# A change to a kernel

A Trainium2 kernel in raw Bass. Each change is traced through the code before it is run; then its result is given, and at the end why.

## The kernel

This version passes the check below. Parts that the changes do not touch are left out, as marked.

~~~python
from contextlib import ExitStack
import numpy as np
import concourse.bass as bass
import concourse.mybir as mybir
from concourse.alu_op_type import AluOpType as ALU
F32 = mybir.dt.float32
BF16 = mybir.dt.bfloat16
I32 = mybir.dt.int32
U32 = mybir.dt.uint32
ACT = mybir.ActivationFunctionType
AX = mybir.AxisListType
P = 128
B, S, D = 16, 128, 256
# ... lines 14 to 71 left out
    def sb(name, shape, dt=F32):
        return ctx.enter_context(nc.sbuf_tensor(f"{stage}_{name}", shape, dt))
# ... lines 74 to 83 left out
def prepare_weights(nc, d, t, ps):
    ctx = ExitStack()
    with ctx:
        sb, sem = open_tensors(nc, ctx, "prepare")
# ... lines 88 to 153 left out
        turns += [(t["mask_q"][:, a, k * P:(k + 1) * P], t["mask_t"][:, k, a * P:(a + 1) * P])
# ... lines 155 to 197 left out
        def _(dve):
# ... lines 199 to 252 left out
            dve.tensor_scalar(t["mask_q"][:, :, :], mask_int[:, :, :], 0, MASKED, ALU.is_equal, ALU.mult).then_inc(rest_made, 1)
# ... lines 254 to 357 left out
    return mm
def weigh_shared(pe, out, probs, values, first):
    at, a = first // SHARED, first // GROUP % 2
    for k in range(2):
        for j in range(GROUP):
            mm = pe.matmul(out[j * 32:(j + 1) * 32, at * D:(at + 1) * D], values[:, 2 * k + at, a, j, :], probs[j][:, k * D:(k + 1) * D],
                           start=(a == 0 and k == 0), stop=(a == 1 and k == 1), skip_group_check=True)
    return mm
def reduce_maxima(dve, att, negmax, bank, n):
    by_group = negmax.rearrange("p (a g) -> p g a", a=2)
    if att.causal:
        return dve.tensor_reduce(by_group[:, 2 * n:2 * n + 2, :], bank[:, :].rearrange("p (g j t) -> p g j t", j=2, t=P),
                                 AX.X, ALU.max, negate=True)
    return dve.tensor_reduce(negmax[:, 2 * n:2 * n + 2], bank[:, :].rearrange("p (m t) -> p m t", t=D), AX.X, ALU.max, negate=True)
def split_maxima(dve, att, negmax, two):
    parts = two[:, 0:4 * att.groups].rearrange("p (a r g) -> p r a g" if att.causal else "p (r g a) -> p r g a", a=2, r=2)
    full = negmax.rearrange("p (a g) -> p a g" if att.causal else "p (g a) -> p g a", a=2)
    dve.tensor_copy(parts[:, 0], full)
    dve.drain()
    return dve.tensor_tensor(parts[:, 1], full, parts[:, 0], ALU.subtract)
def moments(dve, x, stats):
    dve.drain()
    dve.bn_stats(stats[:, 0:6], x)
    dve.drain()
    dve.bn_aggr(stats[:, 6:8], stats[:, 0:6])
    dve.drain()
    return dve.tensor_scalar(stats[:, 8:9], stats[:, 7:8], EPS, None, ALU.add)
def row_scales(dve, x, q):
    dve.tensor_reduce(q[:, 1:2], x, AX.X, ALU.max, apply_absolute_value=True)
    dve.drain()
    dve.tensor_scalar(q[:, 1:2], q[:, 1:2], 1e-5, None, ALU.max)
    dve.drain()
    dve.reciprocal(q[:, 2:3], q[:, 1:2])
    dve.tensor_scalar(q[:, 0:1], q[:, 1:2], 1.0 / 127.0, None, ALU.mult)
    dve.drain()
    dve.tensor_scalar(q[:, 2:3], q[:, 2:3], 127.0, None, ALU.mult)
    dve.drain()
def round_rows(dve, x, q, whole, rounded):
    dve.tensor_scalar(whole, x, q[:, 2:3], ROUND, ALU.mult, ALU.add)
    dve.drain()
    return dve.tensor_scalar(rounded, whole, ROUND, None, ALU.subtract)
class Slots:
    def __init__(self, window):
        self.window = window
    def batch_at(self, slot, offset):
        b, rest = divmod(slot - offset, self.window)
        return b if rest == 0 and 0 <= b < B else None
    def before(self, slot, offset):
        return min(B, max(0, -(-(slot - offset) // self.window)))
    def lane(self, own, cross, own_banks, cross_banks):
        return Lane(self.window, own, cross, own_banks, cross_banks)
class Lane:
    def __init__(self, window, own, cross, own_banks, cross_banks):
        offsets = [r + n for r, m in cross for n in range(m)]
        assert len(offsets) == cross_banks
        at = sorted([(window * b + own + n, "own", b, n) for b in range(B) for n in range(own_banks)] +
                    [(window * b + r, "cross", b, n) for b in range(B) for n, r in enumerate(offsets)])
        self.place = {(kind, b, n): i for i, (_, kind, b, n) in enumerate(at)}
        self.slot = {s: (kind, b, n) for s, kind, b, n in at}
        assert len(self.slot) == len(at)
    def index(self, kind, b, n):
        return self.place[kind, b, n]
    def group(self, kind, b, n):
        i = self.place[kind, b, n]
        assert i % GROUP == 0
        return i // GROUP
def first_layer_attentions(nc, d, t, ps):
    ctx = ExitStack()
    with ctx:
        sb, sem = open_tensors(nc, ctx, "first")
        x0 = [sb(f"x0_{u}", [P, D]) for u in range(3)]
        kv = [sb(f"kv_{u}", [P, D]) for u in range(3)]
        x1 = [sb(f"x1_{u}", [P, D]) for u in range(4)]
        x2 = [sb(f"x2_{u}", [P, D]) for u in range(2)]
        whole, xq = sb("whole", [P, D]), sb("xq", [P, D], BF16)
        xq_t = sb("xq_t", [P, KT, P], BF16)
        qs, s4 = sb("qs", [P, 4]), sb("s4", [P, 4])
        qk = sb("qk", [P, 2 * D])
        full_a, rest_a, parts_a = sb("full_a", [P, 2 * D]), sb("rest_a", [P, 2 * D]), sb("parts_a", [P, 3, 2 * D], BF16)
        cosd, sind, full_x, rest_x = ([sb(f"{n}_{side}", [P, D]) for side in "qk"] for n in ("cosd", "sind", "full_x", "rest_x"))
# ... lines 438 to 444 stand in the diff
        rden_a = sb("rden_a", [P, 16])
        out_at = sb("out_at", [P, 512])
        heads_a, oq, whole_o, oq_t = sb("heads_a", [P, D]), sb("oq", [P, D], BF16), sb("whole_o", [P, D]), sb("oq_t", [P, KT, P], BF16)
        qo = sb("qo", [P, 4])
        heads_x = sb("heads_x", [P, XG // SHARED * D])
        sums, recips = sb("sums", [P, 32]), sb("recips", [P, 32])
        sum_a, sum_x = sb("sum_a", [P, D]), sb("sum_x", [P, D])
        stats_a, stats_x = sb("stats_a", [P, 10]), sb("stats_x", [P, 10])
        x2_t = sb("x2_t", [P, KT, P])
        bank_a, work, out_x, small_bank = ps[0], ps[1], ps[4], ps[5]
        score_bank, key_bank = ps[2:4], ps[6:8]
        stack_a, row_a, x2_stored = ([sem(f"{n}_{u}") for u in range(2)] for n in ("stack_a_arrived", "maxrows_a_arrived", "x2_stored"))
        x0_loaded, kv_loaded, stack_q, stack_k, row_x = (
            [sem(f"{n}_{u}") for u in range(3)] for n in ("x0_loaded", "kv_loaded", "stack_q_arrived", "stack_k_arrived", "maxrows_x_arrived"))
        scales_made = sem("scales_made")
        xq_made, xq_turned, xq_copied = sem("xq_made"), sem("xq_turned"), sem("xq_copied")
        qk_made, qk_copied, v_made, v_copied = sem("qk_made"), sem("qk_copied"), sem("v_made"), sem("v_copied")
        qk_turned, full_a_made, parts_a_made = sem("qk_turned"), sem("full_a_made"), sem("parts_a_made")
        scored, reduced = sem("scored"), sem("reduced")
        negmax_a_made, negmax_a_turned, rows_a_made = sem("negmax_a_made"), sem("negmax_a_turned"), sem("rows_a_made")
        negmax_x_made, negmax_x_turned, rows_x_made = sem("negmax_x_made"), sem("negmax_x_turned"), sem("rows_x_made")
        key_scored, probs_made, probs_used = sem("key_scored"), sem("probs_made"), sem("probs_used")
        oq_made, oq_turned, oq_copied, o_made, sum_a_made = sem("oq_made"), sem("oq_turned"), sem("oq_copied"), sem("o_made"), sem("sum_a_made")
        var_a_made, rstd_a_made, var_x_made, rstd_x_made = sem("var_a_made"), sem("rstd_a_made"), sem("var_x_made"), sem("rstd_x_made")
        x1_made, x2_made = sem("x1_made"), sem("x2_made")
        xq_rot_made, xk_rot_made, q_rotated, k_rotated, parts_q_made, parts_k_made = (
            sem(n) for n in ("xq_rot_made", "xk_rot_made", "q_rotated", "k_rotated", "parts_q_made", "parts_k_made"))
        xv_made, xv_copied = sem("xv_made"), sem("xv_copied")
        out_copied, out_turned, sums_spread = sem("out_copied"), sem("out_turned"), sem("sums_spread")
        sums_laid, recips_made, recips_laid = sem("sums_laid"), sem("recips_made"), sem("recips_laid")
        out_x_copied, heads_x_made, y_made, sum_x_made = sem("out_x_copied"), sem("heads_x_made"), sem("y_made"), sem("sum_x_made")
        x2_turned, x2_t_copied, logits_made, logits_kept = (sem(n) for n in ("x2_turned", "x2_t_copied", "logits_made", "logits_kept"))
        block = ctx.enter_context(nc.Block())
        slots = Slots(20)
        OWN_SCORES, CROSS_SCORES, OWN_KEYS, CROSS_KEYS = 0, ((44, 16),), 11, ((67, 4), (75, 12))
        LOAD_ROWS, ROW_SCALES, ROUND_ROWS, TURN_ROWS, COPY_ROWS, MAKE_QK, SCALE_QK, MAKE_V, COPY_V, TURN_QK, COPY_QK = -31, -26, -24, -18, -18, -16, -16, -14, -13, -12, -12
        SPLIT_SELF, STACK_FIRST, STACK_SECOND, STACK_THIRD = -10, -9, -8, -7
        OWN_TWO, TURN_OWN_MAXIMA, OWN_ROWS, OWN_VALUES, COPY_OUT, TURN_OUT, OWN_HEADS, HEAD_SCALES, ROUND_HEADS = 3, 5, 5, 16, 17, 19, 21, 23, 24
        TURN_HEADS, COPY_HEADS, MAKE_O, OWN_SUM, ROOT_A, OWN_END = 26, 26, 28, 29, 29, 31
        LOAD_CONTEXT, MAKE_CROSS_K, ROTATE_K, SPLIT_KEYS, STACK_KEYS = 5, 14, 15, 16, 27
        MAKE_CROSS_Q, ROTATE_Q, SPLIT_QUERIES, STACK_QUERIES = 33, 33, 34, 36
        MAKE_CROSS_V, COPY_CROSS_V, CROSS_TWO, TURN_CROSS_MAXIMA, CROSS_ROWS = 57, 57, 59, 61, 61
        CROSS_VALUES = (72, 80, 84, 88)
        COPY_CROSS_OUT, CROSS_RECIPS, LAY_RECIPS, SPREAD_SUMS, CROSS_HEADS, MAKE_Y, CROSS_SUM, ROOT_X, CROSS_END = 89, 92, 93, 96, 97, 99, 100, 101, 105
        STORE_ROWS, TURN_X2, COPY_X2, MAKE_LOGITS, KEEP_LOGITS = 106, 107, 107, 109, 110
        query_lane = slots.lane(OWN_SCORES, CROSS_SCORES, SELF0.banks, CROSS0.banks)
        key_lane = slots.lane(OWN_KEYS, CROSS_KEYS, SELF0.banks, CROSS0.banks)
        SLOTS = range(LOAD_ROWS, slots.window * (B - 1) + KEEP_LOGITS + 1)
        SIDE = 16 * len(TERMS)
        @block.sync
        def _(sp):
            def load_rows(b):
                if b >= 3:
                    sp.wait_ge(sum_a_made, b - 2)
                sp.dma_start(x0[b % 3][:, :], d["x"][b].rearrange("(h c) e -> c h e", c=YC)).then_inc(x0_loaded[b % 3], 16)
            def load_context(b):
                if b >= 3:
                    sp.wait_ge(xv_made, b - 2)
                sp.dma_start(kv[b % 3][:, :], d["ctx_2048"][b].rearrange("(h c) e -> c h e", c=YC)).then_inc(kv_loaded[b % 3], 16)
            def stack_self(b, part):
                sp.wait_ge(parts_a_made, 3 * b + part + 1)
                if part == 0 and b >= 2:
                    sp.wait_ge(key_scored, key_lane.index("own", b - 2, SELF0.banks - 1) + 1)
                stack_part(sp, SELF0, t["stack_self0"][b % 2], parts_a, part, stack_a[b % 2])
            def stack_cross(b, side):
                if b >= 3:
                    sp.wait_ge(key_scored, key_lane.index("cross", b - 3, CROSS0.banks - 1) + 1)
                stack_side(sp, CROSS0, t["stack_cross0"][b % 3], parts_x[side], (parts_q_made, parts_k_made)[side], b, side,
                           (stack_q, stack_k)[side][b % 3])
            def store_rows(b):
                sp.wait_ge(x2_made, b + 1)
                sp.dma_start(d["x_mid"][b], x2[b % 2][:, :]).then_inc(x2_stored[b % 2], 16)
            for s in SLOTS:
                if (b := slots.batch_at(s, LOAD_ROWS)) is not None:
                    load_rows(b)
                if (b := slots.batch_at(s, LOAD_CONTEXT)) is not None:
                    load_context(b)
                if (b := slots.batch_at(s, STACK_QUERIES)) is not None:
                    stack_cross(b, 0)
                if (b := slots.batch_at(s, STACK_FIRST)) is not None:
# ... lines 525 to 536 left out
        def _(pe):
# ... lines 538 to 565 left out
            def own_scores(b, n):
# ... lines 567 to 571 left out
                query_scores(pe, SELF0, score_bank[i % 2], t["stack_self0"][b % 2], n, ident16[:, :], t["causal_q"][:, :]).then_inc(scored, 1)
            def cross_scores(b, n):
# ... lines 574 to 579 left out
                query_scores(pe, CROSS0, score_bank[i % 2], t["stack_cross0"][b % 3], n, ident16[:, :], None).then_inc(scored, 1)
# ... lines 581 to 792 left out
                act.wait_ge(rows_x_made, b + 1)
                lay_maxima(act, CROSS0, t["stack_cross0"][b % 3], rows_x, row_x[b % 3])
            def copy_cross_out(b):
                act.wait_ge(probs_used, key_lane.group("cross", b, 3 * GROUP) + 1)
                if b >= 1:
                    act.wait_ge(y_made, b)
                act.activation(heads_x[:, :], out_x[:, :], ACT.Copy).then_inc(out_x_copied, 1)
                if b >= 1:
                    act.wait_ge(recips_made, b)
                act.wait_ge(out_x_copied, b + 1)
                act.dma_start(sums[:, :], heads_x[XC:P:16, :]).then_inc(sums_laid, 16)
            def lay_recips(b):
                act.wait_ge(recips_made, b + 1)
                act.dma_start(heads_x[XC:P:16, :], recips[:, :]).then_inc(recips_laid, 16)
            def copy_x2(b):
                act.wait_ge(x2_turned, b + 1)
                act.activation(x2_t[:, :, :].rearrange("p a q -> p (a q)"), small_bank[:, 0:D], ACT.Copy).then_inc(x2_t_copied, 1)
            for s in SLOTS:
                kind, b, n = key_lane.slot.get(s, (None, 0, 0))
                if kind is not None:
                    exponential(kind, b, n)
                if (b := slots.batch_at(s, OWN_ROWS)) is not None:
                    own_rows(b)
                if (b := slots.batch_at(s, CROSS_ROWS)) is not None:
                    cross_rows(b)
                if (b := slots.batch_at(s, COPY_CROSS_OUT)) is not None:
                    copy_cross_out(b)
                if (b := slots.batch_at(s, LAY_RECIPS)) is not None:
                    lay_recips(b)
                if (b := slots.batch_at(s, COPY_OUT)) is not None:
                    copy_out(b)
                if (b := slots.batch_at(s, COPY_HEADS)) is not None:
                    copy_heads(b)
                if (b := slots.batch_at(s, COPY_X2)) is not None:
                    copy_x2(b)
                if (b := slots.batch_at(s, COPY_ROWS)) is not None:
                    copy_rows(b)
                if (b := slots.batch_at(s, SCALE_QK)) is not None:
                    scale_qk(b)
                if (b := slots.batch_at(s, COPY_QK)) is not None:
                    copy_qk(b)
                if (b := slots.batch_at(s, COPY_CROSS_V)) is not None:
                    copy_cross_v(b)
        @block.gpsimd
        def _(pool):
            def split_self(b):
                if b >= 1:
                    pool.wait_ge(stack_a[(b - 1) % 2], SELF0.moves * ((b - 1) // 2 + 1))
                pool.wait_ge(full_a_made, b + 1)
                split_parts(pool, full_a[:, :], rest_a[:, :], parts_a, t["ones_bf"][:, 0:1], parts_a_made)
            def split_cross(b, side):
                stacked = (stack_q, stack_k)[side]
                if b >= 1:
                    pool.wait_ge(stacked[(b - 1) % 3], SIDE * ((b - 1) // 3 + 1))
                pool.wait_ge((q_rotated, k_rotated)[side], b + 1)
                pool.tensor_tensor(full_x[side][:, :], cosd[side][:, :], sind[side][:, :], ALU.add)
                pool.drain()
                split_parts(pool, full_x[side][:, :], rest_x[side][:, :], parts_x[side], t["ones_bf"][:, 0:1], (parts_q_made, parts_k_made)[side])
            def root(stats, var, rstd, b):
                pool.wait_ge(var, b + 1)
                pool.tensor_tensor(stats[:, 9:10], stats[:, 8:9], t["minus_half"][:, :], ALU.pow).then_inc(rstd, 1)
            for s in SLOTS:
                if (b := slots.batch_at(s, ROOT_A)) is not None:
                    root(stats_a, var_a_made, rstd_a_made, b)
                if (b := slots.batch_at(s, ROOT_X)) is not None:
                    root(stats_x, var_x_made, rstd_x_made, b)
                if (b := slots.batch_at(s, SPLIT_QUERIES)) is not None:
                    split_cross(b, 0)
                if (b := slots.batch_at(s, SPLIT_SELF)) is not None:
                    split_self(b)
                if (b := slots.batch_at(s, SPLIT_KEYS)) is not None:
                    split_cross(b, 1)
        @block.vector
        def _(dve):
            def row_scales_of(b):
                dve.wait_ge(x0_loaded[b % 3], 16 * (b // 3 + 1))
                if b >= 1:
                    dve.wait_ge(qk_copied, 2 * b)
                row_scales(dve, x0[b % 3][:, :], qs)
                dve.tensor_scalar(s4[:, :], t["mw4"][:, :], qs[:, 0:1], None, ALU.mult).then_inc(scales_made, 1)
# ... lines 873 to 878 stand in the diff
                    dve.wait_ge(probs_used, key_lane.group("own", b - 2, 0) + 1)
                dve.wait_ge(v_made, b + 1)
                dve.tensor_scalar(t["v_self0"][b % 2][:, :, 0:DH], work[:, 0:D].rearrange("p (h c) -> p h c", c=DH), s4[:, 2:3], None, ALU.mult)\
                    .then_inc(v_copied, 1)
            def own_maximum(b, n):
                i = query_lane.index("own", b, n)
                dve.wait_ge(scored, i + 1)
                reduce_maxima(dve, SELF0, negmax_a[:, :], score_bank[i % 2], n).then_inc(reduced, 1)
            def cross_maximum(b, n):
# ... lines 888 to 894 stand in the diff
                if b >= 1:
                    dve.wait_ge(negmax_a_turned, b)
                dve.drain()
                split_maxima(dve, SELF0, negmax_a[:, :], two_a).then_inc(negmax_a_made, 1)
            def cross_two(b):
                if b >= 1:
                    dve.wait_ge(negmax_x_turned, b)
                dve.drain()
                split_maxima(dve, CROSS0, negmax_x[:, :], two_x).then_inc(negmax_x_made, 1)
            def own_heads(b):
                by_bank = bank_a[:, :].rearrange("p (g j c) -> p j g c", j=2, c=32)
                sums_a = rden_a[:, :].rearrange("p (j g) -> p j g", j=2)
                dve.wait_ge(out_turned, b + 1)
                dve.reciprocal(sums_a, by_bank[:, :, :, DH])
                dve.drain()
# ... lines 910 to 920 stand in the diff
                dve.scalar_tensor_tensor(sum_a[:, :], bank_a[:, 0:D], qo[:, 3:4], x0[b % 3][:, :], ALU.mult, ALU.add).then_inc(sum_a_made, 1)
                moments(dve, sum_a[:, :], stats_a).then_inc(var_a_made, 1)
            def own_end(b):
                if b >= 4:
                    dve.wait_ge(xq_rot_made, b - 3)
                dve.wait_ge(rstd_a_made, b + 1)
                dve.tensor_scalar(x1[b % 4][:, :], sum_a[:, :], stats_a[:, 6:7], stats_a[:, 9:10], ALU.subtract, ALU.mult).then_inc(x1_made, 1)
            def rotate(b, side):
                dve.wait_ge((xq_rot_made, xk_rot_made)[side], b + 1)
                if b >= 1:
                    dve.wait_ge((parts_q_made, parts_k_made)[side], 3 * b - 2)
                dve.scalar_tensor_tensor(cosd[side][:, :], work[:, 0:D], t["bqk"][:, side:side + 1], t["cos"][:, :], ALU.add, ALU.mult)
                dve.scalar_tensor_tensor(sind[side][:, :], work[:, D:2 * D], t["bqk_rot"][:, side:side + 1], t["sin"][:, :], ALU.add, ALU.mult)\
                    .then_inc((q_rotated, k_rotated)[side], 1)
            def cross_recips(b):
                dve.wait_ge(sums_laid, 16 * (b + 1))
                if b >= 1:
                    dve.wait_ge(recips_laid, 16 * b)
                dve.reciprocal(recips[:, :], sums[:, :]).then_inc(recips_made, 1)
            def cross_heads(b):
                dve.wait_ge(sums_spread, b + 1)
                dve.tensor_tensor(heads_x[:, :], heads_x[:, :], small_bank[:, :], ALU.mult).then_inc(heads_x_made, 1)
            def cross_sum(b):
                dve.wait_ge(y_made, b + 1)
                dve.scalar_tensor_tensor(sum_x[:, :], small_bank[:, 0:D], t["bo"][:, 0:1], x1[b % 4][:, :], ALU.add, ALU.add).then_inc(sum_x_made, 1)
                moments(dve, sum_x[:, :], stats_x).then_inc(var_x_made, 1)
            def cross_end(b):
                if b >= 2:
                    dve.wait_ge(x2_stored[b % 2], 16 * (b // 2))
                    dve.wait_ge(x2_turned, b - 1)
                dve.wait_ge(rstd_x_made, b + 1)
                dve.tensor_scalar(x2[b % 2][:, :], sum_x[:, :], stats_x[:, 6:7], stats_x[:, 9:10], ALU.subtract, ALU.mult).then_inc(x2_made, 1)
            def keep_logits(b):
                dve.wait_ge(logits_made, b + 1)
                dve.tensor_tensor(t["logits"][:, b, :], small_bank[:, 0:NE], t["bg"][:, :], ALU.add).then_inc(logits_kept, 1)
            for two in (two_a, two_x):
                dve.memset(two[:, :], 0.0)
            dve.drain()
            for s in SLOTS:
                kind, b, n = query_lane.slot.get(s, (None, 0, 0))
                if kind == "own":
                    own_maximum(b, n)
                if kind == "cross":
                    cross_maximum(b, n)
                if (b := slots.batch_at(s, OWN_TWO)) is not None:
                    own_two(b)
                if (b := slots.batch_at(s, CROSS_TWO)) is not None:
                    cross_two(b)
                if (b := slots.batch_at(s, CROSS_RECIPS)) is not None:
                    cross_recips(b)
                if (b := slots.batch_at(s, CROSS_HEADS)) is not None:
                    cross_heads(b)
                if (b := slots.batch_at(s, CROSS_SUM)) is not None:
                    cross_sum(b)
                if (b := slots.batch_at(s, OWN_HEADS)) is not None:
                    own_heads(b)
                if (b := slots.batch_at(s, HEAD_SCALES)) is not None:
                    head_scales(b)
                if (b := slots.batch_at(s, ROUND_HEADS)) is not None:
                    round_heads(b)
                if (b := slots.batch_at(s, OWN_SUM)) is not None:
                    own_sum(b)
                if (b := slots.batch_at(s, OWN_END)) is not None:
                    own_end(b)
                if (b := slots.batch_at(s, CROSS_END)) is not None:
                    cross_end(b)
                if (b := slots.batch_at(s, KEEP_LOGITS)) is not None:
                    keep_logits(b)
                if (b := slots.batch_at(s, ROTATE_Q)) is not None:
                    rotate(b, 0)
                if (b := slots.batch_at(s, ROTATE_K)) is not None:
                    rotate(b, 1)
                if (b := slots.batch_at(s, COPY_V)) is not None:
                    copy_v(b)
                if (b := slots.batch_at(s, ROW_SCALES)) is not None:
# ... lines 996 to 1002 stand in the diff
        queue.dma_start(t[name][:, e, :, :], d[w][e].rearrange("(k p) f -> p k f", p=P)).then_inc(t["expert_loaded"][e], 16)
AHEAD, IOTAS = 3, 5
def route_tokens(nc, d, t, ps):
    ctx = ExitStack()
    with ctx:
        sb, sem = open_tensors(nc, ctx, "route")
        best, best_at = sb("best", [P, B, 8]), sb("best_at", [P, B, 8], U32)
        first_second = sb("first_second", [P, 2, B])
        less = sb("less", [P, B, NE])
        weight = sb("weight", [P, B, NE])
        total, gap, share = sb("total", [P, B]), sb("gap", [P, B]), sb("share", [P, B])
        choice = [sb(f"choice_{n}", [P, B, NE]) for n in range(2)]
        chosen16 = sb("chosen16", [P, B, NE], BF16)
        run = [sb(f"run_{n}", [P, B, NE]) for n in range(2)]
        counts, place = sb("counts", [P, B, NE]), sb("place", [P, B, NE])
        tiles, ends, ends2, base = (sb(n, [P, NE]) for n in ("tiles", "ends", "ends2", "base"))
        slots = sb("slot_numbers", [P, 2, B])
        iota8, iota_t = sb("iota8", [P, NE]), sb("iota_t", [P, TILES])
        reached = sb("reached", [P, TILES, NE])
        owner = sb("owner_numbers", [P, TILES])
        ids_p, ids_b = sb("ids_p", [P, 1]), sb("ids_b", [P, 2, B])
        iota_p = sb("iota_p", [P, P], BF16)
        tile_of, within = sb("tile_of", [P, 2, B]), sb("within", [P, 2, B], BF16)
        in_row, in_tile = sb("in_row", [P, 2, B, P], BF16), sb("in_tile", [P, 2, 2, B, TILES], BF16)
        lists = sb("lists", [P, 2 * TILES])
        b_raw = sb("b_raw", [NE, 2 * FH])
        iotas_made = sem("iotas_made")
        less_made, weight_made = sem("less_made"), sem("weight_made")
        chosen_made, counted = sem("chosen_made"), sem("counted")
        in_row_made, in_tile_made, listed = (sem(n) for n in ("in_row_made", "in_tile_made", "listed"))
        b12_loaded, b3_loaded, b12_turned = sem("b12_loaded"), sem("b3_loaded"), sem("b12_turned")
        block = ctx.enter_context(nc.Block())
        @block.sync
        def _(sp):
            for e in range(AHEAD):
                load_expert(sp, d, t, e)
        @block.gpsimd
        def _(pool):
            for to, pattern in ((iota8[:, :], [[1, NE]]), (iota_t[:, :], [[1, TILES]]), (iota_p[:, :], [[1, P]]), (ids_b[:, :, :], [[0, 2], [1, B]])):
                pool.iota(to, pattern, base=0, channel_multiplier=0, allow_small_or_imprecise_dtypes=True).then_inc(iotas_made, 1)
            pool.iota(ids_p[:, :], [[0, 1]], base=0, channel_multiplier=1, allow_small_or_imprecise_dtypes=True).then_inc(iotas_made, 1)
        @block.tensor
        def _(pe):
            pe.wait_ge(b12_loaded, 32)
            for k in range(2 * FH // P):
                mm = pe.transpose(ps[2][:, k * NE:(k + 1) * NE], b_raw[:, k * P:(k + 1) * P], t["ident"][0:NE, 0:NE])
            mm.then_inc(b12_turned, 1)
            pe.wait_ge(chosen_made, 1)
            flat = chosen16[:, :, :].rearrange("p b e -> p (b e)")
            pe.matmul(ps[0][:, 0:P], t["before16"][:, :], flat, start=True, stop=True)
            pe.matmul(ps[1][:, 0:P], t["ones_bf"][:, :], flat, start=True, stop=True).then_inc(counted, 1)
            pe.wait_ge(in_tile_made, 1)
            for n in range(2):
                pe.wait_ge(in_row_made, n + 1)
                for b in range(B):
                    mm = pe.matmul(ps[3][:, 0:2 * TILES].rearrange("p (i c) -> p i c", c=TILES), in_row[:, n, b, :], in_tile[:, :, n, b, :],
                                   start=(n == 0 and b == 0), stop=(n == 1 and b == B - 1))
            mm.then_inc(listed, 1)
        @block.scalar
        def _(act):
            for n, w in enumerate(("L0_ffn_b1", "L0_ffn_b2")):
                act.dma_start(b_raw[:, n * FH:(n + 1) * FH], d[w]).then_inc(b12_loaded, 16)
            act.dma_start(t["b3"][:, :, :].rearrange("p e f -> p (e f)"), d["L0_ffn_b3"].rearrange("e f -> (e f)").partition_broadcast(P)).then_inc(b3_loaded, 16)
            act.wait_ge(b12_turned, 1)
            act.activation(t["b12"][:, :, :].rearrange("p k e -> p (k e)"), ps[2][:, 0:2 * FH // P * NE], ACT.Copy)
            act.wait_ge(less_made, 1)
            act.activation(weight[:, :, :], less[:, :, :], ACT.Exp)
            act.activation(share[:, :], gap[:, :], ACT.Exp).then_inc(weight_made, 1)
            act.wait_ge(b3_loaded, 16)
        @block.vector
        def _(dve):
            logits = t["logits"]
            for b in range(B):
                dve.max(best[:, b, :], logits[:, b, :])
            dve.drain()
            for b in range(B):
                dve.max_index(best_at[:, b, :], best[:, b, :], logits[:, b, :])
            dve.tensor_tensor(less[:, :, :], logits[:, :, :], best[:, :, 0:1].broadcast_to([P, B, NE]), ALU.subtract)
            dve.tensor_tensor(gap[:, :], best[:, :, 1], best[:, :, 0], ALU.subtract).then_inc(less_made, 1)
            dve.drain()
# ... lines 1083 to 1163 left out
def run_experts(nc, d, t, ps):
    ctx = ExitStack()
    with ctx:
        sb, sem = open_tensors(nc, ctx, "experts")
# ... lines 1168 to 1264 left out
        def _(act):
            act.preload_act_table(ACT.Gelu)
            def first_gelu(n, expert):
# ... lines 1268 to 1270 left out
                for k in range(4):
                    ins = act.activation(hidden1_t[n % 2][:, k, :], turn1_bank[:, k * P:(k + 1) * P], ACT.Gelu, bias=t["b12"][:, k, bass.ds(expert, 1)])
                ins.then_inc(h1_done, 1)
            def second_gelu(n, expert):
# ... lines 1275 to 1277 left out
                for k in range(4):
                    ins = act.activation(hidden2_t[n % 2][:, k, :], turn2_bank[:, k * P:(k + 1) * P], ACT.Gelu, bias=t["b12"][:, 4 + k, bass.ds(expert, 1)])
                ins.then_inc(h2_done, 1)
# ... lines 1281 to 1321 left out
def second_layer_attentions(nc, d, t, ps):
    ctx = ExitStack()
    with ctx:
        sb, sem = open_tensors(nc, ctx, "second")
# ... lines 1326 to 1352 left out
        score_bank, key_bank = ps[2:4], ps[6:8]
# ... lines 1354 to 1452 left out
        def _(pe):
            ident, ident16 = t["ident"], t["ident16"]
            def own_scores(b, n):
# ... lines 1456 to 1460 left out
                query_scores(pe, SELF1, score_bank[i % 2], t["stack_self1"][b % 2], n, ident16[:, :], t["causal_q"][:, :]).then_inc(scored, 1)
            def cross_scores(b, n):
# ... lines 1463 to 1468 left out
                query_scores(pe, CROSS1, score_bank[i % 2], t["stack_cross1"][b % 3], n, ident16[:, :], None).then_inc(scored, 1)
# ... lines 1470 to 1792 left out
        def _(dve):
            def own_maximum(b, n):
                i = query_lane.index("own", b, n)
                dve.wait_ge(scored, i + 1)
                reduce_maxima(dve, SELF1, negmax_a[:, :], score_bank[i % 2], n).then_inc(reduced, 1)
            def cross_maximum(b, n):
                i = query_lane.index("cross", b, n)
                dve.wait_ge(scored, i + 1)
                reduce_maxima(dve, CROSS1, negmax_x[:, :], score_bank[i % 2], n).then_inc(reduced, 1)
# ... lines 1802 to 1916 left out
def retrieve_and_gate(nc, d, t, ps, out):
    ctx = ExitStack()
    with ctx:
        sb, sem = open_tensors(nc, ctx, "retrieve")
# ... lines 1921 to 2120 left out
        def _(dve):
# ... lines 2122 to 2129 left out
            def select_pairs(m):
# ... lines 2131 to 2139 left out
                dve.match_replace(flat_left, top[:, :], flat_sums, -3.0e38)
# ... lines 2141 to 2231 left out
def program(nc, d, out):
    ctx = ExitStack()
    with ctx:
        sb, sem = open_tensors(nc, ctx, "kept")
        t = {}
        for name, shape, dt in [
            ("ident", [P, P], F32), ("ident16", [P, P], BF16), ("before", [P, P], F32), ("before16", [P, P], BF16),
            ("causal_q", [P, 512], BF16), ("causal_t", [P, 512], BF16), ("cos", [P, D], F32), ("sin", [P, D], F32),
            ("mask_q", [P, 2, D], BF16), ("mask_t", [P, 2, D], BF16), ("minus_half", [P, 1], F32), ("ones_bf", [P, P], BF16),
# ... lines 2241 to 2295 left out
    for name, shape in SCRATCH.items():
# ... lines 2297 to 2300 left out
~~~

## The check

Each version is built for the chip and then run in the instruction-level simulator with its race detector on. The run must end, and the outputs must be finite and agree with the reference within bounds. A version can fail by a data race, a semaphore race, a deadlock, NaN or inf, wrong values, a read of memory that it has not written, or a refusal by the build. The simulator fills memory that was never written with NaN and refuses most reads of bytes that still belong to an earlier tile.

## Change 1, to the kernel above

~~~diff
--- before.py
+++ after.py
@@ -438,7 +438,7 @@
         parts_x = [sb(f"parts_x_{side}", [P, 3, D], BF16) for side in "qk"]
         negmax_a, two_a = sb("negmax_a", [P, 16]), sb("two_a", [P, P], BF16)
         negmax_x, two_x = sb("negmax_x", [P, 2 * XG]), sb("two_x", [P, P], BF16)
-        masked = [sb(f"masked_{a}", [P, D], BF16) for a in range(2)]
+        masked = [sb(f"masked_{a}", [P, D], BF16) for a in range(16)]
         rows_a, rows_x = sb("rows_a", [4 * SELF0.groups, P], BF16), sb("rows_x", [4 * CROSS0.groups, P], BF16)
         RING = 3 * GROUP
         probs = [sb(f"probs_{n}", [P, 512]) for n in range(RING)]
@@ -873,6 +873,7 @@
             def round_rows_of(b):
                 if b >= 1:
                     dve.wait_ge(xq_turned, b)
+                dve.drain()
                 round_rows(dve, x0[b % 3][:, :], qs, whole[:, :], xq[:, :]).then_inc(xq_made, 1)
             def copy_v(b):
                 if b >= 2:
@@ -888,7 +889,7 @@
                 i = query_lane.index("cross", b, n)
                 dve.wait_ge(scored, i + 1)
                 for a in range(2):
-                    ins = dve.tensor_tensor_reduce(masked[a][:, :], score_bank[i % 2][:, a * D:(a + 1) * D], t["mask_q"][:, a, :], -1.0, 3.0e38,
+                    ins = dve.tensor_tensor_reduce(masked[(2 * i + a) % 16][:, :], score_bank[i % 2][:, a * D:(a + 1) * D], t["mask_q"][:, a, :], -1.0, 3.0e38,
                                                    ALU.add, ALU.min, negmax_x[:, 2 * n + a:2 * n + a + 1])
                 ins.then_inc(reduced, 1)
             def own_two(b):
@@ -910,11 +911,13 @@
                 dve.tensor_tensor(heads_a[:, :].rearrange("p (j g c) -> p j g c", j=2, c=DH), by_bank[:, :, :, 0:DH],
                                   sums_a.unsqueeze(3).broadcast_to([P, 2, SELF0.groups, DH]), ALU.mult)
             def head_scales(b):
+                dve.drain()
                 row_scales(dve, heads_a[:, :], qo)
                 dve.tensor_scalar(qo[:, 3:4], t["mw4"][:, 3:4], qo[:, 0:1], None, ALU.mult)
             def round_heads(b):
                 if b >= 1:
                     dve.wait_ge(oq_turned, b)
+                dve.drain()
                 round_rows(dve, heads_a[:, :], qo, whole_o[:, :], oq[:, :]).then_inc(oq_made, 1)
             def own_sum(b):
                 dve.wait_ge(o_made, b + 1)
@@ -996,7 +999,6 @@
                     row_scales_of(b)
                 if (b := slots.batch_at(s, ROUND_ROWS)) is not None:
                     round_rows_of(b)
-                dve.drain()
 def load_expert(queue, d, t, e):
     weights = (("L0_ffn_W1", "w1"), ("L0_ffn_W2", "w2"), ("L0_ffn_W3", "w3"))
     for w, name in weights:
~~~

### Trace

1. The diff, hunk by hunk.
   - `masked` grows from 2 to 16 tiles of [P, D] BF16, 512 B per partition each: 14 × 512 = 7168 B more.
   - `round_rows_of` gains a drain before `round_rows`; it touches qs, whole, xq.
   - `cross_maximum` writes `masked[(2 * i + a) % 16]`; score_bank, mask_q and negmax_x columns are as before.
   - `head_scales` and `round_heads` each gain a leading drain; they touch heads_a, qo, whole_o, oq.
   - The `dve.drain()` closing each slot goes. No semaphore count changes.

2. Space and indices. The kept tensors' shapes are left out, so no total can be formed; 7 KiB is small beside about 208 KiB. With i = 20, `(40 + a) % 16` gives 8, 9; the largest index is 15, inside the list. Operand dtypes and engine are unchanged.

3. Which Vector work now shares no drain? Taking slots modulo 20, drains remain at 0 (`moments` in cross_sum), 1 (own_heads), 3 (own_two, head_scales), 4 (round_heads), 9 (own_sum), 14 (row_scales), 16 (round_rows) and 19 (cross_two). The Trainium skill's Vector engine page says program order alone does not make a same-engine read-after-write safe; this trace asks one of these or a semaphore of every conflicting Vector pair.

4. masked reuse. Cross maxima of b = 0 run at slots 44 to 59. Neighbouring slots use different tiles; reuse comes at distance 8 in i. Mid-run, 8 slots always span a drain. Does the tail? For b = 15 they run at 344 to 359. The last own_sum is at 329, row_scales at 274, cross_sum at 340 and 360, so slots 344 and 352 have no drain between them. The wait `dve.wait_ge(scored, i + 1)` remains. Scores alternate over `score_bank[i % 2]`; Tensor's wait on `reduced` is in left-out lines. If it guards the bank, score i implies maximum i - 2 completed, which covers distance 8. That wait is not printed, but the bank's reuse needs it with or without the removed drain.

5. negmax. Each maximum writes its own columns. own_two at slot 3 and cross_two at 59 both drain before `split_maxima`, after that slot's maximum. The next overwrite of negmax_x is at 64, after own_two(3) at 63; in the tail, cross_two(14) at 339 is followed by cross_sum(12) at 340, then 344. Closed.

6. Own heads. own_heads(0) at 21 writes rden_a, drains, writes heads_a. head_scales at 23 starts with the new drain before `row_scales` reads heads_a. Its last line writes qo[:, 3:4]; the new drain at 24 precedes own_sum at 29, which reads it. whole_o is written after the drain, then drained inside `round_rows`. For b = 15 the slots are 321, 323, 324, 329, the same order.

7. Row scales. row_scales_of(0) at -26 ends by writing s4. round_rows_of at -24 drains, so copy_v at -13 reads a landed s4. In the prologue, copy_v(0) reads s4 at -13 and row_scales_of(1) rewrites it at -6; the drains inside `row_scales` stand before that write. qs[:, 2:3] is drained at the end of `row_scales`. whole is protected by the new drain when `round_rows_of(1)` rewrites it.

8. Sums and ends. `moments` opens with a drain, so sum_a and sum_x are landed. own_end waits rstd_a_made, chained through var_a_made to the last moments instruction; stats[:, 6:8] was drained before that. own_end(b) overwrites x1[b % 4] at 20b + 31, while cross_sum(b - 4) read it at 20b + 20 with drains after. sum_x: cross_end(14) reads at 385 and cross_sum(15) writes at 400; between them heads_x_made from 397, a later Vector instruction on a strict FIFO, feeds y_made. sum_a: own_end(14) at 311, drain at 323, own_sum(15) at 329.

9. Rotation, reciprocals, heads. rotate waits on parts made by Pool, whose chain includes the previous cosd and sind. cross_recips waits sums_laid and recips_laid. cross_heads waits sums_spread; heads_x is refilled only after y_made. x2 reuse waits x2_stored and x2_turned. None leaned on the slot drain.

10. End of stage. keep_logits(15) at slot 410 writes `t["logits"][:, 15, :]` with no drain after it, and route_tokens starts with `dve.max(best[:, b, :], logits[:, b, :])`. Does anything stand between? The `nc.Block()` exit and a new block do; its exit is not printed. In route_tokens the Scalar engine likewise leaves its block with only a semaphore wait, and the tensors are released there, so the boundary must order engines. This is residual risk, though at b = 0 to 15 the `max` calls reach element 15 last.

11. Weighing. Every same-engine pair found has a retained drain, a new drain, or a semaphore chain. The riskiest new access is the masked tile rewritten at slot 352 after 344, closed by `dve.wait_ge(scored, i + 1)` with the two-bank alternation. The logits handover at the block boundary is second. The forecast is a pass.

Verdict before the run: it passes the check (chance of passing: 88 in 100).

### Result

The version passed the check.

## Why change 1 passed

A near version failed with a data race:

~~~text
RaceCondition: Single-core race (core 0)
WRITE(first_masked_0) without proper synchronization with prior op WRITE(first_masked_0) which is DVE instruction #184, but this WRITE is only synchronized with DVE instructions through #182.
[cut]
~~~

From that version to this one:

~~~diff
--- before.py
+++ after.py
@@ -439,5 +439,5 @@
         negmax_a, two_a = sb("negmax_a", [P, 16]), sb("two_a", [P, P], BF16)
         negmax_x, two_x = sb("negmax_x", [P, 2 * XG]), sb("two_x", [P, P], BF16)
-        masked = [sb(f"masked_{a}", [P, D], BF16) for a in range(2)]
+        masked = [sb(f"masked_{a}", [P, D], BF16) for a in range(16)]
         rows_a, rows_x = sb("rows_a", [4 * SELF0.groups, P], BF16), sb("rows_x", [4 * CROSS0.groups, P], BF16)
         RING = 3 * GROUP
@@ -874,4 +874,5 @@
                 if b >= 1:
                     dve.wait_ge(xq_turned, b)
+                dve.drain()
                 round_rows(dve, x0[b % 3][:, :], qs, whole[:, :], xq[:, :]).then_inc(xq_made, 1)
             def copy_v(b):
@@ -889,5 +890,5 @@
                 dve.wait_ge(scored, i + 1)
                 for a in range(2):
-                    ins = dve.tensor_tensor_reduce(masked[a][:, :], score_bank[i % 2][:, a * D:(a + 1) * D], t["mask_q"][:, a, :], -1.0, 3.0e38,
+                    ins = dve.tensor_tensor_reduce(masked[(2 * i + a) % 16][:, :], score_bank[i % 2][:, a * D:(a + 1) * D], t["mask_q"][:, a, :], -1.0, 3.0e38,
                                                    ALU.add, ALU.min, negmax_x[:, 2 * n + a:2 * n + a + 1])
                 ins.then_inc(reduced, 1)
@@ -911,4 +912,5 @@
                                   sums_a.unsqueeze(3).broadcast_to([P, 2, SELF0.groups, DH]), ALU.mult)
             def head_scales(b):
+                dve.drain()
                 row_scales(dve, heads_a[:, :], qo)
                 dve.tensor_scalar(qo[:, 3:4], t["mw4"][:, 3:4], qo[:, 0:1], None, ALU.mult)
@@ -916,4 +918,5 @@
                 if b >= 1:
                     dve.wait_ge(oq_turned, b)
+                dve.drain()
                 round_rows(dve, heads_a[:, :], qo, whole_o[:, :], oq[:, :]).then_inc(oq_made, 1)
             def own_sum(b):
~~~

The easiest place to break is the unread output `masked`. Without the slot-end `dve.drain()`, two neighbouring cross maxima with no retained drain between them, such as those at slots 45 and 46, have only `dve.wait_ge(scored, i + 1)` between them. Scores alternate over `score_bank[i % 2]`, so score i likely waits for maximum i - 2, not i - 1; Tensor's wait is left out.

The near version wrote `masked[a]`, so each slot rewrote `first_masked_0` from the slot before. Its message says the prior write is DVE #184 while synchronization reaches only #182. The message does not name the slots.

Now `masked[(2 * i + a) % 16]` reuses a tile after 8 maxima. Mid-run a retained drain lies between. In the tail, slots 344 and 352 have none, and the lagging wait covers the distance.

`heads_a` is the other real risk: `head_scales(15)` at slot 323 has no own_two drain before it, so the new `dve.drain()` orders it after own_heads at 321. For b below 15, own_two's drain in the same slot would do.

That a same-engine dependency on Vector needs synchronization in this check comes from the message for write after write; for read after write, the Trainium skill's Vector engine page says that program order alone does not make it safe.

The trace in hindsight. The forecast was right. Step 4 decided it: distance 8, slots 344 and 352 without a drain, and the `scored` wait that covers them. The counts hold: 14 × 512 = 7168, drains at 0, 1, 3, 4, 9, 14, 16 and 19 modulo 20, cross_sum at 340 and 360. Step 4 rested on Tensor's left-out wait on `reduced`; the pass, with no drain between slots 344 and 352, supports it. Step 10 guessed that the block boundary orders the logits handover; the pass settles that for the checker, not for a chip. The unformed space total of step 2 is settled by the build.

To carry over. When a per-slot drain is removed, list each Vector tile rewritten in neighbouring slots, unread outputs included, and compare its reuse distance with how far back the remaining wait reaches. Check the last batches too, where drains of later batches no longer run.
